# A change to a kernel

A Trainium2 kernel in raw Bass. Each change is traced through the code before it is run; then its result is given, and at the end why.

## The inputs

From the reference program:

~~~python
kernel_name = 'mk_vit_tower_d1_tok_img768_r4_92568a'
~~~

The reference program's inputs, by name, type and shape:

~~~text
x: float32 [16, 3, 64, 64]
L0_tok_W0: float32 [64, 48]
L0_tok_b0: float32 [64]
L0_tok_W1: float32 [64, 192]
L0_tok_b1: float32 [64]
L0_tok_W2: float32 [64, 768]
L0_tok_b2: float32 [64]
L0_tok_Wf: float32 [192, 192]
L0_tok_bf: float32 [192]
L0_tok_idx0: int32 [4096]
L0_tok_idx1: int32 [1024]
L0_tok_idx2: int32 [256]
L0_attn_w_inp: float32 [1, 192, 576]
L0_attn_b_inp: float32 [576]
L0_attn_w_out: float32 [1, 192, 192]
L0_attn_b_out: float32 [192]
L0_attn_omega: float32 [16, 16]
L0_ffn_v_w: float32 [192]
L0_ffn_v_b: float32 []
L0_ffn_gate_w: float32 [192, 8]
L0_ffn_gate_b: float32 [8]
L0_ffn_w1: float32 [8, 192, 768]
L0_ffn_b1: float32 [8, 768]
L0_ffn_w2: float32 [8, 768, 192]
L0_ffn_b2: float32 [8, 192]
L0_ffn_out_w: float32 [2, 192]
L0_ffn_out_b: float32 [192]
L0_ffn_bk_scale: float32 [192]
~~~

## The kernel

This version passes the check below. Parts that the changes do not touch are left out, as marked.

~~~python
from contextlib import ExitStack
import numpy as np
import concourse.bass as bass
from concourse import mybir
F32, F32R, BF16 = mybir.dt.float32, mybir.dt.float32r, mybir.dt.bfloat16
U32, I32 = mybir.dt.uint32, mybir.dt.int32
ALU = mybir.AluOpType
ACT = mybir.ActivationFunctionType
AX = mybir.AxisListType.X
P = 128
B, T, D = 16, 256, 192
NT = B * T // P
TJ = T // P
KH = D // 2
EMB = 64
H, DH, NF = 12, 16, 16
HW = NF + 1
VW = DH + 1
GH = 4
NG = H // GH
NE, FF = 8, 768
GP = 5 * (NE + 1)
# ... lines 23 to 28 left out
UNITS = B
UF = NE * FF // UNITS
UT = UF // P
# ... lines 32 to 42 left out
def wait_apart(eng, sem, value):
    eng.wait_ge(sem, value)
    eng.nop(nofuse=True)
def tokens_block(nc, a, ident_r, ew1, h_dram, x2_dram, tbl_dram):
    with ExitStack() as ctx:
        sb = lambda n, s, d=F32: ctx.enter_context(nc.sbuf_tensor("t_" + n, s, d))
        sem = lambda n: ctx.enter_context(nc.semaphore(n))
        ident, made = ident_r[:].bitcast(F32), sb("made", [P, P])
# ... lines 51 to 71 left out
        RING = 4
        raw = hs[:].rearrange("p b j d -> p (b j d)").rearrange("p (n r f) -> p n r f", n=2, r=RING)
        raw_a, raw_b = raw[:, 0], raw[:, 1]
        bank = [ctx.enter_context(nc.psum_tensor(f"tk{i}", [P, 512], F32)) for i in range(8)]
# ... lines 76 to 95 left out
        def _(sp):
# ... lines 97 to 101 left out
            sp.dma_start(top[0:EMB], a["w0_b0"].unsqueeze(1).broadcast_to([EMB, B, EMB])).then_inc(top_in, 16)
            sp.dma_start(fine[EMB:P], a["up1"].unsqueeze(1).broadcast_to([EMB, B, T])).then_inc(up1_in, 16)
            sp.wait_ge(pads_ready, 3)
            sp.dma_start(tbl_dram.rearrange("(p n) c -> p (n c)", p=P), pads[:].rearrange("p n c -> p (n c)")).then_inc(pads_out, 16)
            sp.dma_start(x2_dram[B * T:].rearrange("(j p) c -> p j c", j=2), no_row[:].unsqueeze(1).broadcast_to([P, 2, XW])).then_inc(pads_out, 16)
# ... lines 107 to 119 left out
        def _(pool):
# ... lines 121 to 128 left out
            def gather(out, src, col, done):
                pool.indirect_dma_start(out=out, out_offset=None, in_=src,
                                        in_offset=bass.IndirectOffsetOnAxis(ap=idx[:, col:col + 1], axis=0)
# ... lines 132 to 145 left out
        def _(pe):
            pe.wait_ge(const_ready, 3)
            for n, (what, k) in enumerate(groups):
# ... lines 149 to 151 left out
                if what == "t2":
                    if k == 0:
                        pe.wait_ge(got2, 32)
                    for m in range(4):
                        b, j = (4 * k + m) // 2, m % 2
                        last = pe.transpose(ps[0:48, m * P:(m + 1) * P], g2[:, j, b], ident[:])
                elif what == "t1":
                    if k == 0:
                        pe.wait_ge(regrouped1, 1)
                    for m in range(4):
                        last = pe.transpose(ps[0:96, m * P:(m + 1) * P], r1[:, 4 * k + m].rearrange("p j q -> p (j q)"), ident[:])
                elif what == "p2":
# ... lines 164 to 166 left out
                    for j in range(16):
                        last = pe.matmul(ps[EMB:P, 0:B * 16], w2[:, j], v[:, j % 2, j // 2], start=j == 0, stop=j == 15)
                elif what == "p1":
                    wait_out(pe, ("t1", 2), ("t1", 3))
                    for j in range(2):
                        last = pe.matmul(ps[0:EMB, :], w1[:, j], t1[:, 8 * k:8 * k + 8, j], start=j == 0, stop=j == 1)
                elif what == "mix":
# ... lines 174 to 177 left out
                    for c in range(2):
                        b, cut = 2 * k + c, slice(c * D, (c + 1) * D)
                        pe.matmul(ps[0:EMB, cut], top[:, b], wf02[:], start=True, stop=True)
                        last = pe.matmul(ps[EMB:P, cut], o1[:, b * 64:(b + 1) * 64], wf1[:], start=True, stop=True)
                elif what == "t0":
# ... lines 183 to 186 left out
                    for m in range(4):
                        last = pe.transpose(ps[0:EMB, m * P:(m + 1) * P], r0[:, t, 4 * c + m], ident[:])
                else:
# ... lines 190 to 193 left out
                    for m in range(2):
                        b = 2 * c + m
                        last = pe.matmul(ps[:, m * D:(m + 1) * D], fine[:, b, t * P:(t + 1) * P], mix[:, b], start=True, stop=True)
                last.then_inc(group_done, 1)
        weights_before = {("t1", 0): (0,), ("t1", 1): (0,), ("p2", 0): range(1, NE), ("p1", 0): range(1, NE)}
        def copy_out(eng, par, copy, add_bias, weights):
            for n, (what, k) in enumerate(groups):
# ... lines 201 to 208 left out
                if what == "t0" and k % 4 == (par - number[("t0", k - k % 4)]) % 2:
                    t, half = k // 4, slice(8 * par, 8 * par + 8)
                    if t == 0:
                        eng.wait_ge(params_in, 16 * 8)
                        copy(r0[:, par, :, 48:], up2[:, par].unsqueeze(1).broadcast_to([P, B, 16])).then_inc(up2_spread, 1)
# ... lines 214 to 240 left out
        def _(dve):
# ... lines 242 to 245 left out
            def low_parts(e):
                dve.wait_ge(w1_high, 2 * e + 1)
                dve.tensor_tensor(w1l[:, e], raw_a[:, e % RING], w1h[:, e].bitcast(F32), ALU.subtract).then_inc(w1_low, 1)
                dve.wait_ge(w1_high, 2 * e + 2)
                dve.tensor_tensor(w1s[EMB:P, e], raw_b[EMB:P, e % RING], w1s[EMB:P, e].bitcast(F32), ALU.subtract
# ... lines 251 to 261 left out
def attention_block(nc, a, keep, h_dram, out, x2_dram, tbl_dram):
    ident_r, count, pot = keep["ident_r"], keep["count"], keep["pot"]
    ident = ident_r[:].bitcast(F32)
    w2s = keep["w2s"]
    out_tokens = out[0:B * T].rearrange("(b j p) d -> b p j d", j=TJ, p=P)
    x2_tokens = x2_dram[0:B * T].rearrange("(b j p) d -> b p j d", j=TJ, p=P)
    NP = H // 2
    HC = H // 2
    CF = HC * NF
    CV = HC * VW
    with ExitStack() as ctx:
        sb = lambda n, s, d=F32: ctx.enter_context(nc.sbuf_tensor("a_" + n, s, d))
        raw = sb("raw", [P, UT, D])
        ps = lambda n, s: ctx.enter_context(nc.psum_tensor("a_" + n, s, F32))
        sem = lambda n: ctx.enter_context(nc.semaphore(n))
        causal = sb("causal", [P, P], BF16)
        before = sb("before", [P, P], BF16)
        ones = sb("ones", [P, P], BF16)
        block_mask = sb("block_mask", [CF, HC, VW], BF16)
        own_head = sb("own_head", [CF, 2])
# ... lines 282 to 288 left out
        stats, mv, rstd1 = sb("stats", [P, TJ, 6]), sb("mv", [P, TJ, 2]), sb("rstd1", [P, TJ])
        var_eps = {n: sb("var_eps_" + n, [P, TJ]) for n in ("rstd1_ready", "rstd2_ready")}
# ... lines 291 to 296 left out
        feat = [sb(f"feat{j}", [P, 2 * H, NF]) for j in range(TJ)]
        split = [sb(f"split{j}", [P, 2 * H, 3, NF], F32R) for j in range(TJ)]
        values = sb("values", [P, 2, TJ * H + 1, VW])
        qb_t = sb("qb_t", [CF, NP, TJ, 2, P], F32R)
        kf_t = sb("kf_t", [CF, NP, T], F32R)
        qf_t = sb("qf_t", [CF, 2, P])
        state = sb("state", [CF, 2, CV])
        masked_both = sb("masked", [P, 2, GH, P])
        masked = [masked_both[:, i] for i in range(2)]
        early = masked_both[0:KH].rearrange("p n h t -> p (n h t)")
        wqk_t = early[:, 0:4 * (D + 1)].rearrange("p (n d) -> p n d", n=4)
        omega = early[:, 4 * (D + 1):4 * (D + 1) + HC * HW].rearrange("p (h f) -> p h f", h=HC)
# ... lines 309 to 311 left out
        stats2, mv2, rstd2 = sb("stats2", [P, TJ, 6]), sb("mv2", [P, TJ, 2]), sb("rstd2", [P, TJ])
# ... lines 313 to 315 left out
        gap, prob, total = sb("gap", [P, TJ]), sb("prob", [P, TJ]), sb("total", [P, TJ])
# ... lines 317 to 321 left out
        FA, FB = ps("fa", [P, 1024]), ps("fb", [P, 1024])
        R = [FA[:, 0:512], FA[:, 512:1024], FB[:, 0:512], FB[:, 512:1024]]
        S = [ps(f"s{i}", [P, GH, P]) for i in range(2)]
        AB = ps("ab", [P, 512])
        M = ps("misc", [P, 512])
        names = """w_in setup pool_const h_in xn_ready xnT_done xnT_out qk_done v_done v_out top_done shift_done
            feat_raw exp_done hi_ready lo_ready qT_done kT_done qf_done qT_out kT_out qf_out state_done state_out
            s_done s_out av_done att_ready attT_done attT_out proj_done h2_ready xn2_ready xn2T_done xn2T_out logit_done
            logit_out found gap_ready prob_ready picked chosen_ready counted slots_ready prefix_done place_step rows_ready
            scattered h2_stored x2_stored dve_step w_done gated tail rstd1_ready rstd2_ready norm_step att_step
            raw_in high low""".split()
# ... lines 333 to 335 left out
        SPARE = 4 * P - 2 * VW
# ... lines 337 to 347 left out
        fixed = lambda i: isinstance(i, int)
        known = lambda i: min(i, B) if fixed(i) else i
        @block.sync
        def _(sp):
# ... lines 352 to 357 left out
            def load_h(b):
                sp.dma_start(hb[:, b % 4], h_dram[:, bass.ds(b, 1)].rearrange("p b (j d) -> p (b j) d", j=TJ)
                             ).then_inc(s["h_in"], 16)
            def emit(i, one, two, tail, choice):
                if one and not (fixed(i) and i == B - 1):
                    if not fixed(i) or i >= 3:
# ... lines 364 to 367 left out
                if one:
                    if not (fixed(i) and i == 0):
                        wait_apart(sp, s["low"], i)
                    sp.dma_start(raw[:], a["ew2"][:, bass.ds(i, 1)].rearrange("k u f d -> k (u f) d")).then_inc(s["raw_in"], 16)
                if tail:
                    wait_apart(sp, s["h2_ready"], i - 1)
                    sp.dma_start(out_tokens[bass.ds(i - 2, 1)].rearrange("b p j d -> (b p) j d"),
                                 hb[:, (i + 2) % 4]).then_inc(s["h2_stored"], 16)
                    wait_apart(sp, s["xn2_ready"], i - 1)
                    rows = x2_tokens[bass.ds(i - 2, 1)].rearrange("b p j d -> (b p) j d")
# ... lines 378 to 384 left out
        def _(pool):
# ... lines 386 to 390 left out
            g.memset(block_mask[:], 1.0).then_inc(s["setup"], 1)
# ... lines 392 to 407 left out
            g.affine_select(out=block_mask[:], in_=block_mask[:], compare_op=ALU.is_ge, fill=0.0, base=0,
                            pattern=[[-NF, HC], [0, VW]], channel_multiplier=1).then_inc(s["setup"], 1)
            g.affine_select(out=own_head[:, 0:1], in_=own_head[:, 0:1], compare_op=ALU.is_gt, fill=0.0, base=CF // 2,
                            pattern=[[0, 1]], channel_multiplier=-1).then_inc(s["setup"], 1)
            g.affine_select(out=own_head[:, 1:2], in_=own_head[:, 1:2], compare_op=ALU.is_ge, fill=0.0, base=-(CF // 2),
                            pattern=[[0, 1]], channel_multiplier=1).then_inc(s["setup"], 1)
            pool.wait_ge(s["setup"], NSETUP + 5)
            g.affine_select(out=block_mask[:], in_=block_mask[:], compare_op=ALU.is_gt, fill=0.0, base=NF,
                            pattern=[[NF, HC], [0, VW]], channel_multiplier=-1).then_inc(s["setup"], 1)
            def rstd(ready, b, mv, out, sem_name, count):
                wait_apart(pool, s[sem_name], count)
                g.tensor_scalar(var_eps[ready][:], mv[:, :, 1], EPS_LN, None, ALU.add).then_inc(s[ready], 1)
                pool.wait_ge(s[ready], 2 * b + 1)
                g.tensor_tensor(out[:], var_eps[ready][:], minus_half[:], ALU.pow).then_inc(s[ready], 1)
            def low_part(i, j):
                wait_apart(pool, s["hi_ready"], 4 * i + 2 * j + 2)
                for n, c in ((0, 1), (1, 2)):
                    own = slice(n * H, (n + 1) * H)
                    g.tensor_tensor(split[j][:, own, c], feat[j][:, own], split[j][:, own, 0].bitcast(F32), ALU.subtract
# ... lines 427 to 434 stand in the diff
                    wait_apart(pool, s["rows_ready"], 3 * (i - 2))
                    for j in range(TJ):
                        for k in range(2):
                            pool.indirect_dma_start(
# ... lines 439 to 452 stand in the diff
            first = AB[:, o:o + 2 * VW].rearrange("p (n v) -> p n v", v=VW)
            part, seg, col = first.ap
            return bass.AP(tensor=first.tensor, offset=first.offset, ap=[part, (SPARE - o, 2), seg, col])
        @block.tensor
        def _(pe):
            pe.wait_ge(s["w_in"], 160)
            pe.wait_ge(s["dve_step"], 2)
            for half, rows_n in ((0, KH), (1, KH + 1)):
                for n in range(4):
                    last = pe.matmul(R[half][0:rows_n, n * 6 * HW:(n + 1) * 6 * HW],
                                     wqk_t[:, n, half * KH:half * KH + rows_n],
                                     omega.rearrange("d h f -> d (h f)"), start=True, stop=True)
            last.then_inc(s["w_done"], 1)
            pe.wait_ge(s["gated"], 2)
            pe.wait_ge(s["dve_step"], 4)
            pe.wait_ge(s["setup"], NSETUP + 6)
            def turn(dst, src, n=KH):
                for c in range(2):
                    for j in range(TJ):
                        last = pe.transpose(dst[0:KH, c * T + j * P:c * T + (j + 1) * P],
                                            src[:, j, c * KH:(c + 1) * KH], ident[:])
                return last
# ... lines 475 to 488 stand in the diff
                def average_before():
                    pe.wait_ge(s["state_out"], i)
                    pe.wait_ge(s["qf_out"], i)
                    for c in range(2):
# ... lines 493 to 499 stand in the diff
                        pe.wait_ge(s["v_out"], i)
                    o = j * 2 * P + g * GH * VW
                    pe.wait_ge(s["s_out"], 6 * b + n + 1)
# ... lines 503 to 509 stand in the diff
                def qk(j):
                    for c in range(2):
                        last = pe.matmul(R[1 - j][:, 0:2 * H * HW], xn_t[0:KH + c, c, j * P:(j + 1) * P],
                                         wqkv[0:KH + c, c, 0:2 * H * HW], start=c == 0, stop=c == 1)
                    last.then_inc(s["qk_done"], 1)
                def turn_keys(j):
                    for n in range(NP):
                        last = pe.matmul(FB[0:CF, n * P:(n + 1) * P],
                                         split[j][:, H + 2 * n:H + 2 * n + 2].rearrange("p h c f -> p (h c f)"),
                                         ident_r[:], start=True, stop=True)
                    last.then_inc(s["kT_done"], 1)
                def turn_queries(j):
                    for n in range(NP):
                        last = pe.matmul(FA[0:CF, n * P:(n + 1) * P],
                                         split[j][:, 2 * n:2 * n + 2].rearrange("p h c f -> p (h c f)"),
                                         ident_r[:], start=True, stop=True)
                    last.then_inc(s["qT_done"], 1)
                if two:
                    score(0)
                    score(1)
                if tail:
# ... lines 531 to 536 stand in the diff
                        pe.wait_ge(s["counted"], i - 3)
                    pe.wait_ge(s["state_out"], known(i))
                    pe.wait_ge(s["logit_out"], i - 2)
                    all_of = M[:, 0:TJ * NE].rearrange("p (j e) -> p j e", j=TJ)
                    pe.matmul(all_of, before[:], chosen[:], start=True, stop=False)
# ... lines 542 to 549 stand in the diff
                        pe.wait_ge(s["qT_out"], TJ * i)
                        pe.wait_ge(s["qf_out"], i)
                    turn(R[0], xn).then_inc(s["xnT_done"], 1)
                if two:
                    score(2)
                if tail:
                    pe.wait_ge(s["attT_out"], i - 1)
                    for j in range(TJ):
                        for c in range(2):
                            last = pe.matmul(R[2][:, j * D:(j + 1) * D], att_t[0:KH + c, c, j * P:(j + 1) * P],
                                             w_out[0:KH + c, c], start=c == 0, stop=c == 1)
                    last.then_inc(s["proj_done"], 1)
                if one:
                    pe.wait_ge(s["xnT_out"], i + 1)
                    qk(0)
                if one:
                    if not (fixed(i) and i == 0):
                        pe.wait_ge(s["kT_out"], TJ * i)
                    for j in range(TJ):
                        for c in range(2):
                            last = pe.matmul(R[3][:, j * D:(j + 1) * D], xn_t[0:KH + c, c, j * P:(j + 1) * P],
                                             wqkv[0:KH + c, c, 2 * H * HW:], start=c == 0, stop=c == 1)
                    last.then_inc(s["v_done"], 1)
                if two:
                    average_before()
                if one:
                    qk(1)
                if two:
                    average(1)
                if tail:
                    pe.wait_ge(s["xn2_ready"], i - 1)
                    pe.wait_ge(s["v_out"], known(i + 1))
                    if not one:
                        pe.wait_ge(s["kT_out"], TJ * B)
                    turn(R[3], xn2).then_inc(s["xn2T_done"], 1)
                if two:
                    average(2)
                    score(3)
                if tail:
                    pe.wait_ge(s["xn2T_out"], i - 1)
                    pe.wait_ge(s["state_out"], known(i))
                    if choice:
                        pe.wait_ge(s["slots_ready"], i - 2)
                    for j in range(TJ):
                        for c in range(2):
                            last = pe.matmul(M[:, 2 * CV + j * GP:2 * CV + (j + 1) * GP].rearrange("p (n e) -> p n e", e=NE + 1),
                                             xn2_t[0:KH + c, c, j * P:(j + 1) * P],
                                             w_gate[0:KH + c, c].unsqueeze(1).broadcast_to([KH + c, GP // (NE + 1), NE + 1]),
                                             start=c == 0, stop=c == 1)
                    last.then_inc(s["logit_done"], 1)
                if two:
                    score(4)
                    score(5)
                    average(3)
                if one:
                    if tail:
# ... lines 606 to 610 left out
                if one:
                    pe.wait_ge(s["shift_done"], TJ * (i + 1))
                    pe.wait_ge(s["lo_ready"], 4 * i + 2)
                    turn_queries(0)
                if two:
                    average(4)
                if one:
                    pe.wait_ge(s["lo_ready"], 4 * (i + 1))
                    pe.wait_ge(s["kT_out"], TJ * i + 1)
                    turn_keys(1)
# ... lines 621 to 626 stand in the diff
                        pe.wait_ge(s["found"], 4 * (i - 1))
                        pe.wait_ge(s["logit_out"], i - 1)
                    for c in range(2):
                        last = pe.matmul(M[0:CF, c * CV:(c + 1) * CV], feat[0][:, H + c * HC:H + (c + 1) * HC].rearrange("p h f -> p (h f)"),
# ... lines 631 to 643 stand in the diff
            act.wait_ge(s["w_done"], 1)
            for half, n in ((0, KH), (1, KH + 1)):
                act.mul(wqkv[0:n, half, 0:2 * H * HW], R[half][0:n, 0:2 * H * HW], float(DH) ** -0.25
                        ).then_inc(s["gated"], 1)
            act.wait_ge(s["setup"], NSETUP + 6)
            act.wait_ge(s["dve_step"], 4)
            def emit(i, one, two, tail, choice):
                b = i - 1
                def features(j):
                    act.wait_ge(s["shift_done"], TJ * i + j + 1)
                    act.activation(feat[j][:], feat[j][:], ACT.Exp).then_inc(s["exp_done"], 1)
                    act.wait_ge(s["exp_done"], 4 * i + 2 * j + 1)
                    act.activation(feat[j][:], feat[j][:], ACT.Identity, bias=eps_col[:, 0:1]).then_inc(s["exp_done"], 1)
                    if not (fixed(i) and i == 0):
                        act.wait_ge(s["qT_done"], TJ * (i - 1) + j + 1)
                        act.wait_ge(s["kT_done"], TJ * (i - 1) + j + 1)
                    act.wait_ge(s["exp_done"], 4 * i + 2 * j + 2)
                    for n, at in ((0, slice(0, 3, 2)), (1, slice(0, 2))):
                        own = slice(n * H, (n + 1) * H)
                        act.copy(split[j][:, own, at], feat[j][:, own].unsqueeze(2).broadcast_to([P, H, 2, NF])
                                 ).then_inc(s["hi_ready"], 1)
# ... lines 665 to 677 stand in the diff
                    last.then_inc(s["qT_out"], 1)
                if tail:
                    act.wait_ge(s["attT_done"], i - 1)
                    act.copy(att_t[0:KH].rearrange("d c t -> d (c t)"), R[2][0:KH]).then_inc(s["attT_out"], 1)
                if one:
                    act.wait_ge(s["xnT_done"], i + 1)
                    act.copy(xn_t[0:KH].rearrange("d c t -> d (c t)"), R[0][0:KH]).then_inc(s["xnT_out"], 1)
                    act.wait_ge(s["raw_in"], 16 * (i + 1))
                    act.copy(w2s[:, bass.ds(i, 1), :, 0:D].rearrange("k u f d -> k (u f) d"), raw[:]).then_inc(s["high"], 1)
                    act.wait_ge(s["v_done"], i + 1)
                    act.copy(values[:, i % 2, 0:TJ * H, 0:DH], R[3][:, 0:TJ * D].rearrange("p (h d) -> p h d", d=DH)
                             ).then_inc(s["v_out"], 1)
                    features(0)
                if tail:
                    act.wait_ge(s["xn2T_done"], i - 1)
                    act.copy(xn2_t[0:KH].rearrange("d c t -> d (c t)"), R[3][0:KH]).then_inc(s["xn2T_out"], 1)
                if one:
                    features(1)
# ... lines 696 to 710 stand in the diff
            v = nc.vector
            steps = [0]
            def then(ins):
                steps[0] += 1
                ins.then_inc(s["dve_step"], 1)
                dve.wait_ge(s["dve_step"], steps[0])
            dve.wait_ge(s["w_in"], 160)
            then(v.tensor_reduce(top[0:KH, 0:6], omega[:, :, 0:NF], AX, ALU.add))
            then(v.tensor_scalar(omega[:, :, NF], top[0:KH, 0:6], 0.5, None, ALU.mult))
            then(v.memset(count[:], 0.0))
            then(v.memset(eps_col[:], EPS_F))
            dve.wait_ge(s["setup"], NSETUP + 6)
            def norm_stats(src, stats, mv, sem_name, b):
# ... lines 724 to 726 left out
                for j in range(TJ):
                    v.bn_aggr(mv[:, j], stats[:, j]).then_inc(s[sem_name], 1)
            def norm_apply(src, mv, rstd, dst, sem_name, done, rstd_ready, b):
                dve.wait_ge(s[rstd_ready], 2 * (b + 1))
                for j in range(TJ):
                    v.tensor_scalar(dst[:, j], src[:, j], mv[:, j, 0:1], rstd[:, j:j + 1], ALU.subtract, ALU.mult
                                    ).then_inc(s[done if j else sem_name], 1)
            def bc(ap, n):
                return ap.unsqueeze(2).broadcast_to([P, ap.shape[1], n])
            def stats1(b):
                wait_apart(dve, s["h_in"], 16 * (b + 1))
                norm_stats(hb[:, b % 4], stats, mv, "norm_step", b)
            def apply1(b):
                if not (fixed(b) and b == 0):
                    dve.wait_ge(s["xnT_done"], b)
                dve.wait_ge(s["norm_step"], 5 * b + 4)
                norm_apply(hb[:, b % 4], mv, rstd1, xn, "norm_step", "xn_ready", "rstd1_ready", b)
            def feature_scores(i, j):
# ... lines 745 to 754 left out
                if not (fixed(i) and i == 0):
                    dve.wait_ge(s["lo_ready"], 4 * (i - 1) + 2 * j + 2)
                    dve.wait_ge(s["qf_done" if j else "state_done"], i)
                v.tensor_tensor(feat[j][:], sc[:, :, 0:NF], bc(shift[:], NF), ALU.subtract).then_inc(s["shift_done"], 1)
            def mask(i, n):
                dve.wait_ge(s["s_done"], 6 * (i - 1) + n + 1)
                if not (fixed(i) and i == 1) or n >= 2:
                    dve.wait_ge(s["av_done"], 6 * (i - 1) + n - 1)
                v.tensor_tensor(masked[n % 2], S[n % 2][:], causal[:].unsqueeze(1).broadcast_to([P, GH, P]), ALU.mult
                                ).then_inc(s["s_out"], 1)
            def emit(i, one, two, tail, choice):
# ... lines 766 to 775 stand in the diff
                    feature_scores(i, 0)
                if two:
                    mask(i, 2)
                if tail:
                    norm2(i - 2)
                if one:
                    feature_scores(i, 1)
                if two:
                    mask(i, 3)
                if more:
                    stats1(i + 1)
                if tail:
                    top_two(i - 2)
                if two:
                    mask(i, 4)
                if two:
                    mask(i, 5)
                if tail:
                    choose(i - 2)
                if more:
# ... lines 796 to 808 stand in the diff
                n = 2 * b
                dve.wait_ge(s["av_done"], 6 * (b + 1))
                v.tensor_scalar(by_j, ab[:, :, :, DH], EPS_F * NF, None, ALU.add).then_inc(s["att_step"], 1)
                dve.wait_ge(s["att_step"], n + 1)
                v.reciprocal(den[:], den[:]).then_inc(s["att_step"], 1)
                dve.wait_ge(s["att_step"], n + 2)
                if not fixed(b) or b >= 1:
                    dve.wait_ge(s["attT_done"], b)
                    dve.wait_ge(s["xn2T_done"], b)
                    dve.wait_ge(s["x2_stored"], 32 * b)
                v.tensor_tensor(att[:].rearrange("p j (h d) -> p j h d", d=DH), ab[:, :, :, 0:DH],
                                by_j.unsqueeze(3).broadcast_to([P, TJ, H, DH]), ALU.mult
                                ).then_inc(s["att_ready"], 1)
            def project(b):
                h2 = hb[:, b % 4] if fixed(b) else hb[:, (b + 4) % 4]
# ... lines 824 to 827 left out
                norm_stats(h2, stats2, mv2, "tail", b)
            def norm2(b):
                h2 = hb[:, b % 4] if fixed(b) else hb[:, (b + 4) % 4]
                dve.wait_ge(s["attT_done"], b + 1)
                dve.wait_ge(s["tail"], 5 * b + 4)
                norm_apply(h2, mv2, rstd2, xn2, "tail", "xn2_ready", "rstd2_ready", b)
            def top_two(b):
                lg = M[:, 2 * CV:2 * CV + TJ * GP].rearrange("p (j e) -> p j e", j=TJ)
# ... lines 836 to 841 left out
                v.tensor_tensor(gap[:], best[:, :, 1], best[:, :, 0], ALU.subtract).then_inc(s["gap_ready"], 1)
                v.tensor_scalar(pot[:, bass.ds(b, 1)].rearrange("p b j -> p (b j)"), lg[:, :, NE], -V_MAX, V_MAX,
                                ALU.max, ALU.min).then_inc(s["logit_out"], 1)
            def choose(b):
                dve.wait_ge(s["found"], 4 * b + 4)
                v.tensor_tensor(pick[:], eight[:].unsqueeze(1).unsqueeze(1).broadcast_to([P, 2, TJ, NE]),
                                where[:, :, 0:2].rearrange("p j k -> p k j").unsqueeze(3).broadcast_to([P, 2, TJ, NE]),
# ... lines 849 to 851 left out
            def place(b):
                n = 4 * b
                dve.wait_ge(s["prefix_done"], b + 1)
                v.tensor_tensor(slot_e[:], M[:, 0:TJ * NE].rearrange("p (j e) -> p j e", j=TJ),
                                region[:].unsqueeze(1).broadcast_to([P, TJ, NE]), ALU.add).then_inc(s["slots_ready"], 1)
                v.tensor_tensor(count[:], count[:], chosen[:], ALU.add).then_inc(s["counted"], 1)
                wait_apart(dve, s["prob_ready"], b + 1)
                v.tensor_scalar(total[:], prob[:], 1.0, None, ALU.add).then_inc(s["place_step"], 1)
                dve.wait_ge(s["slots_ready"], b + 1)
                v.tensor_tensor(sel[:], pick[:], slot_e[:].unsqueeze(1).broadcast_to([P, 2, TJ, NE]), ALU.mult
                                ).then_inc(s["place_step"], 1)
                if not fixed(b) or b >= 1:
# ... lines 864 to 872 left out
                v.tensor_tensor(entry[:, 1, :, 1], prob[:], entry[:, 0, :, 1], ALU.mult).then_inc(s["rows_ready"], 1)
# ... lines 874 to 876 left out
def experts_block(nc, a, keep, x2_dram, tbl_dram, out, v_dram, g_dram, spec_dram):
    ident_r, count, pot = keep["ident_r"], keep["count"], keep["pot"]
    ident = ident_r[:].bitcast(F32)
# ... lines 880 to 884 left out
    with ExitStack() as ctx:
        sb = lambda n, s, d=F32: ctx.enter_context(nc.sbuf_tensor("e_" + n, s, d))
        ps = lambda n, s: ctx.enter_context(nc.psum_tensor("e_" + n, s, F32))
        sem = lambda n: ctx.enter_context(nc.semaphore(n))
        w1h, w1l, w1s = (keep[n][:].rearrange("p (e u) f -> p e (u f)", e=NE) for n in ("w1h", "w1l", "w1s"))
        w2s = keep["w2s"][:].rearrange("p (e u) f d -> p e (u f) d", e=NE)
# ... lines 891 to 941 left out
        XT = ps("xt", [P, 2, TW])
        HID = ps("hidden", [P, 4, 2, TW])
        Y = ps("yp", [P, 2, 512])
        SPEC = ps("spec_p", [P, 512])
# ... lines 946 to 958 left out
        def _(sp):
# ... lines 960 to 965 left out
            sp.dma_start(scale, a["bk_scale"].broadcast_to([P, D])).then_inc(s["spec_w_in"], 16)
            sp.wait_ge(s["table_ready"], 2)
            for i in range(NTILE):
# ... lines 969 to 971 left out
                sp.dma_start(tag[:, i % 8], tbl_dram[bass.ds(at, TW)].rearrange("(j p) c -> p j c", j=2)).then_inc(tag_in[i % 8], 16)
        @block.gpsimd
        def _(pool):
# ... lines 975 to 984 left out
            g.tensor_tensor(row_of[:], ident[:, 0:NE], ident[:, 32:32 + NE], ALU.add).then_inc(s["row_of_ready"], 1)
# ... lines 986 to 991 left out
            def gather(i):
# ... lines 993 to 995 left out
                for j in range(2):
                    pool.indirect_dma_start(out=x[:, i % 2, j], out_offset=None, in_=x2_dram,
                                            in_offset=bass.IndirectOffsetOnAxis(ap=tag[:, i % 8, j, 0:1].bitcast(U32), axis=0)
# ... lines 999 to 1001 left out
            for i in range(NTILE):
# ... lines 1003 to 1007 left out
                for j in range(2):
                    pool.indirect_dma_start(out=out, in_=y[:, j], in_offset=None,
                                            out_offset=bass.IndirectOffsetOnAxis(ap=tag[:, i % 8, j, 0:1].bitcast(U32), axis=0),
# ... lines 1011 to 1019 left out
        def _(pe):
# ... lines 1021 to 1023 left out
            pe.transpose(Y[0:NT, 0, 0:P], pot[:].rearrange("p b j -> p (b j)"), ident[:]).then_inc(s["pot_done"], 1)
# ... lines 1025 to 1028 left out
            def turn(i, par, nth):
# ... lines 1030 to 1032 left out
                for c in range(2):
                    for j in range(2):
                        last = pe.transpose(XT[:, c, j * P:(j + 1) * P], x[:, par, j, c * P:(c + 1) * P], ident[:])
                last.then_inc(s["x_turned"], 1)
# ... lines 1037 to 1052 left out
            def second(i):
                e = pe.value_load(ex_i[0:1, bass.ds(i, 1)], min_val=0, max_val=NE - 1)
                if not (isinstance(i, int) and i == 0):
                    pe.wait_ge(s["y_ready"], 2 * i)
                w = lambda f, n: w2s[:, bass.ds(e, 1), f, 0:n].rearrange("p e d -> p (e d)")
                for f in range(FT):
# ... lines 1059 to 1061 left out
                    for j in range(2):
                        c = slice(j * P, (j + 1) * P)
                        pe.matmul(Y[:, j, 0:2 * D], hh[:, f, c], w(f, 2 * D), start=f == 0, stop=False, skip_group_check=True)
                        last = pe.matmul(Y[:, j, 0:D], hl[:, f, c], w(f, D), start=False, stop=False, skip_group_check=True)
                    if f % 2:
                        last.then_inc(s["y_half"], 1)
# ... lines 1068 to 1070 left out
            def spectrum(b):
# ... lines 1072 to 1074 left out
                for j in range(TJ):
                    last = pe.matmul(SPEC[:, j * D:(j + 1) * D], gf[0:EMB + 1, b % 2, j * P:(j + 1) * P], w_spec[0:EMB + 1], start=True, stop=True)
                last.then_inc(s["spec_done"], 1)
# ... lines 1078 to 1097 left out
        def _(act):
# ... lines 1099 to 1105 left out
            def high(i):
                act.wait_ge(s["x_turned"], i + 1)
                act.copy(xh[:], XT[:]).then_inc(s["x_high"], 1)
            high(0)
            def emit(i, front, back_):
                if front:
                    e = act.value_load(ex_i[0:1, bass.ds(i, 1)], min_val=0, max_val=NE - 1)
                    if not (isinstance(i, int) and i == 0):
                        act.wait_ge(s["hid_low"], 3 * i)
                    for f in range(FT):
                        act.wait_ge(s["hid_done"], FT * i + f + 1)
                        act.activation(hid[:, f], HID[:, f % 4, f // 4], ACT.Gelu_apprx_tanh,
                                       bias=b1[:, bass.ds(e, 1), f]).then_inc(s["hid_ready"], 1)
                    if not (isinstance(i, int) and i == NTILE - 1):
                        high(i + 1)
# ... lines 1121 to 1152 left out
        def _(dve):
# ... lines 1154 to 1166 left out
            then(g.tensor_scalar(jump[:], sums[0][:, PAD:], float(-TW), float(REGION), ALU.mult, ALU.add))
# ... lines 1168 to 1171 left out
            per_tile = lambda ap: ap.unsqueeze(1).broadcast_to([1, NTILE, NE])
            then(g.tensor_tensor(past[:], tile_no[:].unsqueeze(2).broadcast_to([1, NTILE, NE]), per_tile(start), ALU.is_ge))
            then(g.tensor_reduce(ex_f[:], past[:, :, 0:NE - 1], AX, ALU.add))
            g.tensor_copy(ex_i[:], ex_f[:]).then_inc(s["table_ready"], 1)
            then(g.tensor_tensor(past[:], past[:], per_tile(jump[:]), ALU.mult))
            then(g.tensor_reduce(row_f[:], past[:], AX, ALU.add))
            then(g.scalar_tensor_tensor(out=row_f[:], in0=tile_no[:], scalar=float(TW), in1=row_f[:], op0=ALU.mult, op1=ALU.add))
# ... lines 1179 to 1181 left out
            g.tensor_tensor(b2[32:32 + NE], raw_b2[32:32 + NE], b2[32:32 + NE].bitcast(F32), ALU.subtract).then_inc(s["b2_low"], 1)
            dve.wait_ge(s["spec_w_in"], 64)
            g.tensor_tensor(w_spec[:], w_spec[:], scale, ALU.mult).then_inc(s["spec_w"], 1)
            def low_x(i):
# ... lines 1186 to 1188 left out
                g.tensor_tensor(xl[:], XT[:, 0], xh[:, 0].bitcast(F32), ALU.subtract).then_inc(s["x_low"], 1)
                g.tensor_tensor(xl1[:], XT[:, 1], xh[:, 1].bitcast(F32), ALU.subtract).then_inc(s["x_low"], 1)
            expert = {}
            def stage(i):
# ... lines 1193 to 1195 left out
                for n, w in enumerate((w1h, w1l, w1s)):
                    g.tensor_copy(w1[:, i % 2, n], w[:, bass.ds(e, 1)].rearrange("p e f -> p (e f)").bitcast(F32)).then_inc(s["staged"], 1)
# ... lines 1198 to 1202 left out
            def chain_setup():
# ... lines 1204 to 1207 left out
                chain(g.tensor_scalar(turn_x[:, :, :, 0], turn_x[:, :, :, 1], -1.0, None, ALU.mult))
# ... lines 1209 to 1213 left out
            def chain_step(k):
                chain(g.tensor_tensor(part[:, 0], sol[:, k + 1], sol[:, k], ALU.add))
                chain(g.tensor_tensor(part[:, 1], sol[:, k + 1, :, :, ::-1],
                                      turn_x[:, k].unsqueeze(2).broadcast_to([LANES, SEG, 2, 2]), ALU.mult))
                chain(g.tensor_tensor(sol[:, k + 2], part[:, 0], part[:, 1], ALU.add))
            def chain_carries():
                for c in range(2):
                    m = sol[:, SL + 1, :, 0, c]
                    chain(g.scalar_tensor_tensor(out=part[:, 0, :, 0, c], in0=m, scalar=-1.0, in1=m, op0=ALU.mult, op1=ALU.max))
                chain(g.tensor_tensor(size, part[:, 0, :, 0, 0], part[:, 0, :, 0, 1], ALU.max))
                chain(g.reciprocal(size, size))
                per_seg = size.unsqueeze(2).broadcast_to([LANES, SEG, 2])
                for r in range(2):
                    m = sol[:, SL + 1 - r]
                    chain(g.tensor_tensor(carry[:, :, r, 0, :, 0], m[:, :, :, 0], per_seg, ALU.mult))
                    chain(g.tensor_tensor(carry[:, :, r, 1, :, 0], m[:, :, :, 1], per_seg, ALU.mult))
                    chain(g.tensor_copy(carry[:, :, r, 1, :, 1], carry[:, :, r, 0, :, 0]))
                    chain(g.tensor_scalar(carry[:, :, r, 0, :, 1], carry[:, :, r, 1, :, 0], -1.0, None, ALU.mult))
            def chain_carry(n):
                tmp = part[:, 0, 0:4].rearrange("p a b c -> p a (b c)")
                chain(g.tensor_tensor(tmp, carry[:, n].rearrange("p r c u d -> p (r c) (u d)"),
                                      vec[:, n].rearrange("p u c -> p (u c)").unsqueeze(1).broadcast_to([LANES, 4, 4]), ALU.mult))
                chain(g.tensor_reduce(vec[:, n + 1].rearrange("p u c -> p (u c)"), tmp, AX, ALU.add))
            def chain_run(c):
                if c == 0:
                    chain(g.tensor_copy(coef[:, :, :, 0], vec[:, :, :, 0]))
                    chain(g.tensor_scalar(coef[:, :, :, 1], vec[:, :, :, 1], -1.0, None, ALU.mult))
                else:
                    chain(g.tensor_copy(coef, vec[:, :, :, ::-1]))
                chain(g.tensor_tensor(terms, sol[:, 1:].rearrange("p k s u c -> p k s (u c)"),
                                      coef.rearrange("p s u c -> p s (u c)").unsqueeze(1).broadcast_to([LANES, SL + 1, SEG, 4]),
                                      ALU.mult))
                chain(g.tensor_reduce(run[:, :, :, c], terms, AX, ALU.add))
            def chain_ratio():
                now, before = run[:, 1:], run[:, 0:SL]
                by_c = lambda t: t.rearrange("p c k s -> p k s c")
                chain(g.tensor_tensor(by_c(prod), before, before, ALU.mult))
                chain(g.tensor_tensor(inverse, prod[:, 0], prod[:, 1], ALU.add))
                chain(g.reciprocal(inverse, inverse))
                chain(g.tensor_tensor(by_c(prod), now, before, ALU.mult))
                chain(g.tensor_tensor(ratio[:, 0], prod[:, 0], prod[:, 1], ALU.add))
                chain(g.tensor_tensor(by_c(prod), now, before[:, :, :, ::-1], ALU.mult))
                chain(g.tensor_tensor(ratio[:, 1], prod[:, 1], prod[:, 0], ALU.subtract))
                chain(g.tensor_tensor(ratio, ratio, inverse.unsqueeze(1).broadcast_to([LANES, 2, SL, SEG]), ALU.mult))
            def chain_green():
# ... lines 1259 to 1265 left out
                chain(g.tensor_tensor(z[:, 1], z[:, 1], turn_x[0:B, :, :, 1].rearrange("p k s -> p (k s)"), ALU.subtract))
                chain(g.tensor_tensor(sq, z, z, ALU.mult))
# ... lines 1268 to 1270 left out
                for c in range(2):
                    chain(g.tensor_tensor(in_order(c), ratio[0:B, 1 - c], inverse[0:B], ALU.mult))
# ... lines 1273 to 1295 left out
            for i in range(NTILE + 1):
# ... lines 1297 to 1302 left out
                if i < NTILE:
                    for f in range(0, FT, 2):
                        dve.wait_ge(s["hid_high"], 3 * i + f // 2 + 1)
                        g.tensor_tensor(hl[:, f:f + 2].rearrange("p f t -> p (f t)"), hid[:, f:f + 2].rearrange("p f t -> p (f t)"),
                                        hh[:, f:f + 2].rearrange("p f t -> p (f t)").bitcast(F32), ALU.subtract).then_inc(s["hid_low"], 1)
                        if f == 0 and i + 1 < NTILE:
                            low_x(i + 1)
                if i > 0:
                    for j in range(2):
                        dve.wait_ge(s["low_ready"], 2 * (i - 1) + j + 1)
                        g.scalar_tensor_tensor(out=y[:, j], in0=Y[:, j, 0:D], scalar=tag[:, (i - 1) % 8, j, 1:2], in1=y[:, j],
                                               op0=ALU.mult, op1=ALU.add).then_inc(s["y_ready"], 1)
                if i < NTILE:
                    g.tensor_copy(pick[:], row_of[:, bass.ds(expert[i], 1)].broadcast_to([P, P])).then_inc(s["picked"], 1)
# ... lines 1317 to 1319 left out
def vit_layer(nc, a, out):
# ... lines 1321 to 1324 left out
    with ExitStack() as ctx:
        sb = lambda n, s: ctx.enter_context(nc.sbuf_tensor(n, s, F32))
        ident_r = ctx.enter_context(nc.sbuf_tensor("ident", [P, P], F32R))
        count = ctx.enter_context(nc.sbuf_tensor("count", [P, TJ, NE], BF16))
        pot = sb("pot", [P, B, TJ])
        w1 = {n: ctx.enter_context(nc.sbuf_tensor("x_" + n, [P, UNITS, UF], F32R)) for n in ("w1h", "w1l", "w1s")}
        tokens_block(nc, a, ident_r, w1, h_dram, x2_dram, tbl_dram)
        w2s = ctx.enter_context(nc.sbuf_tensor("x_w2s", [P, UNITS, UT, 2 * D], F32R))
        keep = dict(ident_r=ident_r, count=count, pot=pot, w2s=w2s, **w1)
        attention_block(nc, a, keep, h_dram, out, x2_dram, tbl_dram)
        experts_block(nc, a, keep, x2_dram, tbl_dram, out, v_dram, g_dram, spec_dram)
def layouts(i):
# ... lines 1337 to 1355 left out
    def halves(w, b):
        n = w.shape[1]
        return np.concatenate([w.reshape(2, KH, n).transpose(1, 0, 2), np.broadcast_to(b, (1, 2, n))], 0)
# ... lines 1359 to 1380 left out
~~~

## The check

Each version is built for the chip and then run in the instruction-level simulator with its race detector on. The run must end, and the outputs must be finite and agree with the reference within bounds. A version can fail by a data race, a semaphore race, a deadlock, NaN or inf, wrong values, a read of memory that it has not written, or a refusal by the build. The simulator fills memory that was never written with NaN and refuses most reads of bytes that still belong to an earlier tile.

## Change 1, to the kernel above

~~~diff
--- before.py
+++ after.py
@@ -427,8 +427,6 @@
                                     ).then_inc(s["lo_ready"], 1)
             rstd("rstd1_ready", 0, mv, rstd1, "norm_step", 4)
             def emit(i, one, two, tail, choice):
-                if tail:
-                    rstd("rstd2_ready", i - 2, mv2, rstd2, "tail", 5 * (i - 2) + 4)
                 if choice:
                     if not fixed(i) or i >= 4:
                         pool.wait_ge(s["scattered"], 64 * (i - 3))
@@ -439,14 +437,16 @@
                                 out=tbl_dram, in_=entry[:, k, j], in_offset=None,
                                 out_offset=bass.IndirectOffsetOnAxis(ap=slot[:, k, j:j + 1], axis=0)
                             ).then_inc(s["scattered"], 16)
-                if one:
+                if tail:
+                    rstd("rstd2_ready", i - 2, mv2, rstd2, "tail", 5 * (i - 2) + 4)
+                if one:
+                    wait_apart(pool, s["high"], i + 1)
+                    v = lambda c: w2s[:, bass.ds(i, 1), :, c * D:(c + 1) * D].rearrange("k u f d -> k (u f) d")
+                    g.tensor_tensor(v(1), raw[:], v(0).bitcast(F32), ALU.subtract).then_inc(s["low"], 1)
                     low_part(i, 0)
                     if not (fixed(i) and i == B - 1):
                         rstd("rstd1_ready", i + 1, mv, rstd1, "norm_step", 5 * (i + 1) + 4)
                     low_part(i, 1)
-                    wait_apart(pool, s["high"], i + 1)
-                    v = lambda c: w2s[:, bass.ds(i, 1), :, c * D:(c + 1) * D].rearrange("k u f d -> k (u f) d")
-                    g.tensor_tensor(v(1), raw[:], v(0).bitcast(F32), ALU.subtract).then_inc(s["low"], 1)
             sched(pool, emit)
             pool.wait_ge(s["scattered"], 16 * 4 * B)
         def beside(o):
@@ -475,14 +475,14 @@
             def emit(i, one, two, tail, choice):
                 b = i - 1
                 def score(n):
-                    g, j = n // 2, n % 2
-                    if n < 2:
+                    j, g = n // NG, n % NG
+                    if g == 0:
                         pe.wait_ge(s["kT_out"], TJ * b + j + 1)
                         pe.wait_ge(s["qT_out"], TJ * b + j + 1)
                     if not (fixed(i) and i == 1) or n >= 2:
                         pe.wait_ge(s["s_out"], 6 * b + n - 1)
                     for p in range(2):
-                        last = pe.matmul(S[j][:, 2 * p:2 * p + 2].rearrange("p h t -> p (h t)"),
+                        last = pe.matmul(S[n % 2][:, 2 * p:2 * p + 2].rearrange("p h t -> p (h t)"),
                                          kf_t[:, 2 * g + p, j * P:(j + 1) * P],
                                          qb_t[:, 2 * g + p, j].rearrange("p h t -> p (h t)"), start=True, stop=True)
                     last.then_inc(s["s_done"], 1)
@@ -493,7 +493,7 @@
                         pe.matmul(AB[:, 2 * P + c * CV:2 * P + (c + 1) * CV], qf_t[:, c], state[:, c],
                                   start=False, stop=False, skip_group_check=True)
                 def average(n):
-                    g, j = n // 2, n % 2
+                    j, g = n // NG, n % NG
                     if n == 0:
                         if not fixed(i) or i >= 2:
                             pe.wait_ge(s["att_ready"], i - 1)
@@ -503,7 +503,7 @@
                     for r in range(GH):
                         h = j * H + g * GH + r
                         own_and_zeros = values[:, (i + 1) % 2, h:TJ * H + 1:TJ * H - h]
-                        last = pe.matmul(beside(o + r * VW), masked[j][:, r],
+                        last = pe.matmul(beside(o + r * VW), masked[n % 2][:, r],
                                          own_and_zeros.unsqueeze(1).broadcast_to([P, 2, 2, VW]),
                                          start=n == 0 and r == 0, stop=True, skip_group_check=True)
                     last.then_inc(s["av_done"], 1)
@@ -531,6 +531,8 @@
                     pe.wait_ge(s["att_ready"], i - 1)
                     pe.wait_ge(s["kT_out"], TJ * known(i))
                     turn(R[2], att).then_inc(s["attT_done"], 1)
+                if two:
+                    average(0)
                 if choice:
                     pe.wait_ge(s["chosen_ready"], i - 2)
                     if not fixed(i) or i >= 4:
@@ -542,8 +544,6 @@
                     for j in range(TJ):
                         pe.matmul(all_of, ones[:], count[:, j].unsqueeze(1).broadcast_to([P, TJ, NE]), start=False, stop=False)
                     pe.matmul(M[:, NE:2 * NE], ones[:], chosen[:, 0], start=False, stop=True).then_inc(s["prefix_done"], 1)
-                if two:
-                    average(0)
                 if one:
                     pe.wait_ge(s["xn_ready"], i + 1)
                     if not (fixed(i) and i == 0):
@@ -621,6 +621,13 @@
                 if two:
                     average(5)
                 if one:
+                    pe.wait_ge(s["qT_out"], TJ * i + 1)
+                    for c in range(2):
+                        last = pe.transpose(FA[0:CF, NP * P + c * P:NP * P + (c + 1) * P],
+                                            feat[1][:, c * HC:(c + 1) * HC].rearrange("p h f -> p (h f)"), ident[:])
+                    last.then_inc(s["qf_done"], 1)
+                    turn_queries(1)
+                if one:
                     if not (fixed(i) and i == 0):
                         pe.wait_ge(s["state_out"], i)
                     if tail:
@@ -631,13 +638,6 @@
                                          values[:, i % 2, c * HC:(c + 1) * HC].rearrange("p h v -> p (h v)"),
                                          start=True, stop=True)
                     last.then_inc(s["state_done"], 1)
-                if one:
-                    pe.wait_ge(s["qT_out"], TJ * i + 1)
-                    for c in range(2):
-                        last = pe.transpose(FA[0:CF, NP * P + c * P:NP * P + (c + 1) * P],
-                                            feat[1][:, c * HC:(c + 1) * HC].rearrange("p h f -> p (h f)"), ident[:])
-                    last.then_inc(s["qf_done"], 1)
-                    turn_queries(1)
             sched(pe, emit)
         @block.scalar
         def _(act):
@@ -665,13 +665,13 @@
                 def keys_out(j):
                     act.wait_ge(s["kT_done"], TJ * i + j + 1)
                     if two:
-                        act.wait_ge(s["s_done"], 6 * b + 5 + j)
+                        act.wait_ge(s["s_done"], 6 * b + NG * (j + 1))
                     act.copy(kf_t[:, :, j * P:(j + 1) * P], FB[0:CF, 0:NP * P].rearrange("p (n t) -> p n t", n=NP)
                              ).then_inc(s["kT_out"], 1)
                 def queries_out(j):
                     act.wait_ge(s["qT_done"], TJ * i + j + 1)
                     if two:
-                        act.wait_ge(s["s_done"], 6 * b + 5 + j)
+                        act.wait_ge(s["s_done"], 6 * b + NG * (j + 1))
                     for r in range(2):
                         last = act.activation(qb_t[:, :, j, r], FA[0:CF, 0:NP * P].rearrange("p (n t) -> p n t", n=NP),
                                               ACT.Copy, scale=own_head[:, r:r + 1])
@@ -696,15 +696,16 @@
                     keys_out(0)
                     queries_out(0)
                     keys_out(1)
-                if tail:
-                    act.wait_ge(s["gap_ready"], i - 1)
-                    act.activation(prob[:], gap[:], ACT.Exp).then_inc(s["prob_ready"], 1)
-                if one:
-                    queries_out(1)
+                if one:
                     act.wait_ge(s["qf_done"], i + 1)
                     if two:
                         act.wait_ge(s["av_done"], 6 * b + 2)
                     act.copy(qf_t[:], FA[0:CF, NP * P:(NP + 2) * P].rearrange("p (c t) -> p c t", c=2)).then_inc(s["qf_out"], 1)
+                if tail:
+                    act.wait_ge(s["gap_ready"], i - 1)
+                    act.activation(prob[:], gap[:], ACT.Exp).then_inc(s["prob_ready"], 1)
+                if one:
+                    queries_out(1)
             sched(act, emit)
         @block.vector
         def _(dve):
@@ -766,10 +767,11 @@
                 more = one and not (fixed(i) and i == B - 1)
                 if two:
                     mask(i, 0)
+                    take_state(i - 1)
+                if two:
+                    mask(i, 1)
                 if choice:
                     place(i - 3)
-                if two:
-                    mask(i, 1)
                 if tail:
                     project(i - 2)
                 if one:
@@ -796,13 +798,13 @@
                     apply1(i + 1)
                 if two:
                     normalise(i - 1)
-                if one:
-                    dve.wait_ge(s["state_done"], i + 1)
-                    if two:
-                        dve.wait_ge(s["av_done"], 6 * (i - 1) + 2)
-                    v.tensor_tensor(state[:], M[0:CF, 0:2 * CV].rearrange("p (c x) -> p c x", c=2),
-                                    block_mask[:].rearrange("p h v -> p (h v)").unsqueeze(1).broadcast_to([CF, 2, CV]),
-                                    ALU.mult).then_inc(s["state_out"], 1)
+            def take_state(b):
+                dve.wait_ge(s["state_done"], b + 1)
+                if not fixed(b) or b >= 1:
+                    dve.wait_ge(s["av_done"], 6 * (b - 1) + 2)
+                v.tensor_tensor(state[:], M[0:CF, 0:2 * CV].rearrange("p (c x) -> p c x", c=2),
+                                block_mask[:].rearrange("p h v -> p (h v)").unsqueeze(1).broadcast_to([CF, 2, CV]),
+                                ALU.mult).then_inc(s["state_out"], 1)
             def normalise(b):
                 ab = AB[:].rearrange("p (j x) -> p j x", j=TJ)[:, :, 0:H * VW].rearrange("p j (h v) -> p j h v", v=VW)
                 by_j = den[:].rearrange("p (j h) -> p j h", j=TJ)
~~~

### Trace

1. Hunks in order.
- Pool: `rstd("rstd2_ready", ...)` moves behind the `choice` scatter; the `high` wait and the `low` subtract (`raw`, `w2s`) move ahead of `low_part(i, 0)`.
- PE `score`: `j, g = n // NG, n % NG` with NG = 3; `kT_out`/`qT_out` waits under `g == 0`; bank `S[n % 2]`.
- PE `average`: same index map, `masked[n % 2]`, bank AB.
- PE: `average(0)` moves ahead of the `choice` matmuls into M.
- PE: the `qf` transposes (FA second bank) and `turn_queries(1)` (FA columns 0 to 768) move ahead of the state matmuls.
- ACT: `keys_out`, `queries_out` wait `s_done >= 6b + 3(j + 1)`.
- ACT: the `qf_t` copy moves ahead of the `prob` Exp and `queries_out(1)`.
- DVE: `take_state(i - 1)` follows `mask(i, 0)`; `place` follows `mask(i, 1)`; the state copy at the end of `emit` goes, with its waits carried into `take_state`.

2. Index map. n = 0, 1, 2 give j = 0 and n = 3, 4, 5 give j = 1. `mask` already uses `masked[n % 2]` and `S[n % 2]`, so the three users agree. Reuse of `S[n % 2]` is held by `s_out >= 6b + n - 1`, the mask of n - 2. `score(0)` waits for count 2b + 1, `score(3)` for 2b + 2, each before the first read of its half of `kf_t` and `qb_t`. The offset `o = j * 2 * P + g * GH * VW` takes the same six values.

3. `average_before` adds into AB columns 256 to 460 with `start=False`. It follows `average(0)`, whose first matmul has `start=True`. The Trainium skill, "PSUM — Partial Sum Buffer", states that such a matmul clears the written bits of the whole bank and that later matmuls overwrite where the bit is clear. So `average_before` overwrites, and the j = 1 averages (n = 3, 4, 5) add afterwards. The sum is the same as before.

4. ACT overwrite of `kf_t`, `qb_t`. The j = 0 halves are read by scores 0 to 2, complete at `s_done = 6b + 3`; the j = 1 halves at 6b + 6. At i = 1 the waits are 3 and 6, at i = 15 they are 87 and 90. These match the new readers.

5. `take_state`. At i = 1 it waits `state_done >= 1`, signalled at the end of PE trip 0, and raises `state_out` to 1. At trip i it raises it to i; at i = 16 to 16. PE waits `state_out >= known(i)` in the `choice` block, `>= i` in `average_before`, and `>= i` before the state matmuls. DVE reaches `take_state(i - 1)` after `mask(i, 0)`, which of trip i's PE work needs only `score(0)`, issued before those waits. `place(i - 3)` waits `prefix_done` and comes after `take_state`, so no cycle forms there. The write to `state` waits `av_done >= 6(b - 1) + 2`, the `average(1)` that follows the previous `average_before`. In bank M the DVE read precedes the `choice` matmuls through `state_out`. This part holds.

6. Pool order. The scatter at trip i waits `rows_ready >= 3(i - 2)` from `place(i - 3)`, which DVE runs before `project(i - 2)`, so `rstd2` behind it is reachable. `high >= i + 1` comes from ACT after `xnT_done` and `raw_in >= 16(i + 1)`; SP issues that load after `low >= i` from trip i - 1. `rstd2` needs `project`, which needs `proj_done`; PE reaches it without Pool's trip i. ACT's `high` copy precedes `features(0)`, so `low_part(i, 0)` remains reachable. No wait is left unsatisfiable among the printed lines.

7. Does the moved `qf_t` copy share a bank with a running matmul? FA is `[P, 1024]` fp32, two banks of 512 columns. With NP = 6, the `qf` transposes write columns 768 to 1024, in the second bank, partitions 0 to 96. `turn_queries(1)` writes `FA[0:CF, n * P:(n + 1) * P]` for n = 0 to 5: n = 4 and 5 land at columns 512 to 768, also the second bank, partitions 0 to 96. PE signals `qf_done` and issues `turn_queries(1)` at once, with no wait between them.

8. What held the copy before? In the passing order ACT ran `queries_out(1)` first, whose `act.wait_ge(s["qT_done"], TJ * i + j + 1)` meant that `turn_queries(1)` had completed. After the change the copy of `FA[0:CF, NP * P:(NP + 2) * P]` follows `keys_out(1)` and waits only `qf_done >= i + 1` and, if `two`, `av_done >= 6b + 2`. At i = 0: `keys_out(1)` waits `kT_done >= 2`, signalled by `turn_keys(1)`, which precedes the transposes; then `qf_done >= 1`; then the copy. `qT_done` reaches 2 only when `turn_queries(1)` ends, and ACT waits for 2 only after the copy. At i = 8 the `av_done >= 44` wait is met far earlier, and the picture repeats through i = 15. Nothing on PE waits `qf_out >= i + 1` before `turn_queries(1)`; that wait comes in trip i + 1. So ACT's read of the second bank and PE's writes of n = 4, 5 are unordered. The columns are disjoint, but the Trainium skill, "PSUM — Partial Sum Buffer", states that a TensorE write and a ScalarE read in one bank and quadrant collide even at different columns. This is a bank conflict from trip 0.

9. State matmuls reading `feat[0]`, `values`. They follow `turn_keys(1)` and its `lo_ready` wait as before. DVE's rewrite of `feat[0]` waits `state_done >= i`, that of `feat[1]` waits `qf_done >= i`. ACT rewrites `values[:, i % 2]` two trips later, after `v_done`. Lines 606 to 610 are left out.

10. Next-trip write to FA. `turn(R[0], xn)` waits `qT_out >= TJ * i` and `qf_out >= i`, covering both ACT reads. In the same trip `qT_out >= TJ * i + 1` guards the transposes against `queries_out(0)`. `turn_queries(1)` overwriting `FA` columns 0 to 768 rests on the same wait.

11. Semaphores. ACT's `qf_out`, `prob_ready` and `qT_out` each keep a single producer and their counts per trip. `state_out` still totals 16. No wait gains a second possible source.

12. Weighing. The index changes, the state move and the Pool reorder close on printed waits, and no deadlock appears. The one open fault is step 8: the ACT copy into `qf_t` reads FA's second bank with no order against the last two matmuls of `turn_queries(1)`, on every trip with `one`, first at i = 0. The forecast is a data race in the form of a PSUM bank conflict.

Verdict before the run: it fails with a data race (chance of passing: 10 in 100).

### Result

The version failed with a data race.

~~~text
PsumBankConflict: PSUM bank conflict (core 0): Activation READ(a_fa) and the earlier PE WRITE(a_fa) both use PSUM bank 1, partitions 0-31, and nothing orders them: the earlier instruction is PE instruction #210 and engine Activation is only synchronized with PE instructions through #204.
Prior Instruction I-1188 :  PE Matmult out=[dt.float32@a_fa_set+640:[[1024, 96], [1, 128]]] in=[dt.float32r@ident_set:[[128, 128], [1, 128]], dt.float32r@a_split1_set+480:[[1152, 128], [1, 96]]] start_tensor_calc=True stop_tensor_calc=True tile_size=(128, 128) tile_position=(0, 0)  update:S[b_qT_done]++1
Current Instruction I-2255 : ACT TensorCopy wait:S[b_qf_done]>=1 out=[dt.float32@a_qf_t_set:[[256, 96], [1, 256]]] in=[dt.float32@a_fa_set+768:[[1024, 96], [1, 256]]]  update:S[b_qf_out]++1
~~~

## Trying a fix

Step 8 found it. PE #210 is n = 5 of `turn_queries(1)` at i = 0: column 640, split offset 480. ACT's `qf_t` copy reads from column 768 after `qf_done >= 1`, known only through PE #204, the last transpose. It must also await those six matmuls.

~~~diff
--- before.py
+++ after.py
@@ -699,4 +699,5 @@
                 if one:
                     act.wait_ge(s["qf_done"], i + 1)
+                    act.wait_ge(s["qT_done"], TJ * (i + 1))
                     if two:
                         act.wait_ge(s["av_done"], 6 * b + 2)
~~~

`qT_done >= 2(i + 1)` puts the copy after the last write of `turn_queries(1)`, while the next trip's FA writes already wait for `qf_out >= i`. PE reaches that signal without waiting for this copy or `prob`, so no cycle forms, and no count changes. The moved `qf_t` copy stays ahead of the Exp and `queries_out(1)`. The remaining risk is a second fault in the index, state or Pool moves, none of which shows on the printed waits. Chance of passing: 88 in 100.

The patched version passed the check.

The run confirms that the added `qT_done` wait closes the conflict, and the check found no second fault behind it (the patched version was not run on a chip). It cures the fault. It gives up the overlap of the `qf_t` copy with `turn_queries(1)`, but keeps the copy ahead of the Exp. PE could instead wait `qf_out >= i + 1` before `turn_queries(1)`; that form was not run. No run tested the Pool reorder alone.

## Why change 1 failed

The deciding rule comes from the Trainium skill, "PSUM — Partial Sum Buffer": two engines may not use one bank and quadrant at once, even at disjoint columns. That page says such an overlap raises a collision error on a chip and colliding reads mostly return wrong data. Before the change the wait inside `queries_out(1)` stood ahead of the copy and protected it, because `qT_done` is attached to the last matmul of `turn_queries(1)`.

The trace in hindsight. Steps 7 and 8 decided it. The trace named no second fault, and the run showed none. The patched version keeps the index map, the `s_done` counts, the PE moves, `take_state` and the Pool reorder, so the simulator accepts what steps 2 to 6, 9 and 10 conclude. Step 6 rested partly on left-out lines (the `rows_ready` increments in `place`, the waits in `project`), so step 12 overstated that the Pool reorder closes on printed waits, though the order itself passed. Step 9 flagged its gap.

To carry over. When a PSUM evacuation moves earlier in its engine's stream, list the waits it no longer stands behind, and check every access by another engine to the same bank and quadrant, above all the matmuls issued after its own producer, even at other columns.
